# A change to a kernel

A Trainium2 kernel in raw Bass. Each change is traced through the code before it is run; then its result is given, and at the end why.

## The inputs

From the reference program:

~~~python
kernel_name = 'mk_macaron_d2_jaxref_r8_792da3'
~~~

The reference program's inputs, by name, type and shape:

~~~text
L0_attn_x: float32 [1, 2048, 128]
L0_attn_wq: float32 [128, 128]
L0_attn_wk: float32 [128, 128]
L0_attn_wv: float32 [128, 128]
L0_attn_wo: float32 [128, 128]
L0_attn_bo: float32 [128]
L0_ffn_Wr: float32 [8, 128]
L0_ffn_W1: float32 [8, 128, 512]
L0_ffn_b1: float32 [8, 512]
L0_ffn_Wo: float32 [512, 128]
L0_ffn_bo: float32 [128]
L0_ffn_gamma: float32 [128]
L0_ffn_beta: float32 [128]
L1_attn_W: float32 [384, 128]
L1_attn_b: float32 [384]
L1_ffn_W1: float32 [512, 128]
L1_ffn_b1: float32 [512]
L1_ffn_W2: float32 [128, 512]
L1_ffn_b2: float32 [128]
~~~

## The kernel

This version passes the check below. Parts that the changes do not touch are left out, as marked.

~~~python
from contextlib import ExitStack
import concourse.bass as bass
from concourse import mybir
F32 = mybir.dt.float32
BF16 = mybir.dt.bfloat16
F16 = mybir.dt.float16
I32 = mybir.dt.int32
ALU = mybir.AluOpType
ACT = mybir.ActivationFunctionType
AX = mybir.AxisListType
P = 128
T = 2048
D = 128
NB = T // P
CH = 512
NCH = T // CH
BPC = CH // P
H = 16
DH = D // H
G = 4
NG = H // G
SCALE = float(DH) ** -0.5
E = 8
HID = 512
HT = HID // P
# ... lines 26 to 31 stand in the diff
COLS = P // SLOT
MAX_ROW = TERMS * DH
MAX_PARTS = 2
MAX_UNIT = 16384.0
VW = 32
# ... lines 37 to 39 left out
    def on(self, engine):
        self.engine = engine
        return self
# ... lines 43 to 46 left out
    def wait(self):
        if self.count:
            self.engine.wait_ge(self.semaphore, self.count)
def macaron_layers(nc, x_in, wq, wk, wv, wo, bo, wr, w1, b1, wo2, bo2, gamma, beta,
# ... lines 51 to 54 left out
    def sb(name, shape, dt=F32):
        if name not in buffers:
            buffers[name] = stack.enter_context(nc.sbuf_tensor(name, shape, dt))
        return buffers[name]
    def sem(name):
        names[0] += 1
        return stack.enter_context(nc.semaphore(f"{name}_{names[0]}"))
    with stack:
        blk = stack.enter_context(nc.Block())
        psum = stack.enter_context(nc.psum_tensor("psum", [P, 8, CH], F32))
        x_res = sb("x_res", [P, NB, D])
        ident = sb("ident", [P, P])
        ident_bf = sb("ident_bf", [P, P], BF16)
        later_keys = sb("later_keys", [P, P], BF16)
        ones_mat = sb("ones_mat", [P, P])
        xn = sb("xn", [P, NB, D])
        xn_t = sb("xn_t", [P, T])
        hidden = sb("hidden", [P, 2, HT, CH])
        parts = sb("parts", [P, 8 * 2 * CH], F16)
        x_plus = sb("x_plus", [P, NB, D])
        q_slots = sb("q_slots", [P, NG, T], F16)
        k_slots = sb("k_slots", [P, H, T], F16)
# ... lines 77 to 84 left out
        qk_bias, fb1_col = bias_cols[:, 0:2], bias_cols[:, 2:2 + HT]
        wr_t = sb("wr_t", [P, E])
# ... lines 87 to 93 stand in the diff
        beta_half = sb("beta_half", [P, D])
        rank = sb("rank", [P, E])
# ... lines 96 to 102 stand in the diff
        out_dram = out[0].rearrange("(b p) d -> p b d", p=P)
        class NormScratch:
            def __init__(self, name):
                self.stats = sb(f"{name}_stats", [P, NB, 6])
                self.mean_var = sb(f"{name}_mean_var", [P, NB, 2])
                self.v = sb(f"{name}_v", [P, NB])
                self.rstd = sb(f"{name}_rstd", [P, NB])
                self.tmp = sb(f"{name}_tmp", [P, NB])
        def norm_stats(dve, own, s, src, b0, n):
            own.wait()
            for b in range(b0, b0 + n):
                own(dve.bn_stats(s.stats[:, b, :], src[:, b, :]))
            own.wait()
            for b in range(b0, b0 + n):
                own(dve.bn_aggr(s.mean_var[:, b, :], s.stats[:, b, :]))
            own.wait()
# ... lines 119 to 133 left out
        def norm_apply(dve, s, dst, src, b):
            return dve.tensor_scalar(dst[:, b, :], src[:, b, :], s.mean_var[:, b, 0:1], s.rstd[:, b:b + 1],
                                     ALU.subtract, ALU.mult)
        def bcast_blocks(tile2d, n):
            return tile2d[:, :].rearrange("p (a d) -> p a d", a=1).broadcast_to([P, n, D])
# ... lines 139 to 147 stand in the diff
                    norm_apply(dve, scratch, xn, x_res, b).then_inc(self.ready, 1)
        class Projection:
            V_BANK = 3
            def __init__(self, w_qkv, biased, norms, order):
                self.w_qkv, self.biased, self.norms, self.order = w_qkv, biased, norms, order
                self.xnt_psum, self.xnt_ready = sem("xnt_psum"), sem("xnt_ready")
                self.proj_done, self.hi_ready, self.lo_ready = sem("proj_done"), sem("hi_ready"), sem("lo_ready")
# ... lines 155 to 164 left out
            def transposes(self, pe, n):
                self.norms.wait(pe, self.order[n])
                if n >= 2:
                    pe.wait_ge(self.xnt_ready, n)
                for i in range(BPC):
                    last = pe.transpose(self.t_bank(n)[:, i * P:(i + 1) * P], xn[:, self.order[n] * BPC + i, :], ident[:, :])
                last.then_inc(self.xnt_psum, 1)
# ... lines 172 to 219 left out
        def expert_layer(first, order, given, norms, next_norms, released=None, following=None):
            s1, s2 = NormScratch("norm"), NormScratch("norm_out")
            x_parts = parts[:, 0:4 * CH].rearrange("p (n r t) -> p n r t", n=2, r=2)
            logit = sb("logit", [P, BPC, E])
            top = sb("top", [P, BPC])
            tied = sb("tied", [P, BPC, E])
            onehot = sb("onehot", [P, NB, NPART, E], BF16)
            onehot_t = sb("onehot_t", [NPART * E, 2, CH], BF16)
# ... lines 228 to 231 left out
            MASK_BANKS, DOWN_BANK, PREP_BANK = 4, 6, 7
            xnt_psum, xhi_ready, xnt_ready = sem("xnt_psum"), sem("xhi_ready"), sem("xnt_ready")
            xlo_ready = sem("xlo_ready")
            logits_done, onehot_ready = sem("logits_done"), sem("onehot_ready")
            oht_psum, oht_ready = sem("oht_psum"), sem("oht_ready")
            mask_psum, mask_ready, xmask_ready = sem("mask_psum"), sem("mask_ready"), sem("xmask_ready")
            expert_mm, experts_done = sem("expert_mm"), sem("experts_done")
            gelu_done, down_done, y_ready = sem("gelu_done"), sem("down_done"), sem("y_ready")
            pool_pre = sem("pool_pre")
            if first:
                x_loaded = [sem(f"x_loaded{n}") for n in range(2)]
                w1_loaded = [sem(f"w1_loaded{n}") for n in range(2)]
# ... lines 244 to 251 stand in the diff
                w1_in = q_slots[:, :, :].rearrange("p a t -> p (a t)").bitcast(F32).rearrange("p (e i) -> p e i", e=E)
                taken = [0]
# ... lines 254 to 264 left out
                wmax = sb("wmax", [P, 3])
                wmax_col = sb("wmax_col", [P, 1])
                wmax_row = sb("wmax_row", [1, 1])
# ... lines 268 to 270 left out
                qk_max = sb("qk_max", [P, 3])
                qk_max_row = sb("qk_max_row", [3, 1])
                qk_max_diag = sb("qk_max_diag", [3, 3])
# ... lines 274 to 281 stand in the diff
                    return bass.AP(tensor=ap.tensor, offset=ap.offset, ap=[[0, P], [1, ap.shape[0]]])
                @blk.sync
                def _(sp):
                    w1_dram = w1.rearrange("e d i -> d e i")
                    sp.dma_start(x_res[:, 0:BPC, :], x_dram[:, 0:BPC, :]).then_inc(x_loaded[0], 16)
                    sp.dma_start(w1_in[:, 0:E // 2, :], w1_dram[:, 0:E // 2, :]).then_inc(w1_loaded[0], 16)
# ... lines 288 to 291 left out
                    for dst, src in ((bo2_bc[:, :], row(bo2)),
# ... lines 293 to 297 left out
                                     (col_in[2:2 + HT, :], fb1.rearrange("(t p) -> t p", p=P)),
                                     (w_qkv0[:, 0, :], wq), (w_qkv0[:, 1, :], wk), (w_qkv0[:, 2, :], wv),
# ... lines 300 to 305 stand in the diff
                    sp.dma_start(slot_dram[0][:, TERMS, :, :],
                                 k_slots[:, 1, :]).then_inc(rest_rows_stored, 16)
                    sp.dma_start(slot_dram[1][:, TERMS, MAX_PARTS:DH, :],
                                 k_slots[0:H * (DH - MAX_PARTS), 1, :]).then_inc(rest_rows_stored, 16)
                    sp.dma_start(slot_dram[1][:, TERMS, 0:MAX_PARTS, :],
                                 k_slots[0:H * MAX_PARTS, 0, :]).then_inc(rest_rows_stored, 16)
                    sp.wait_ge(rest_rows_stored, 16 * 3)
                    sp.wait_ge(b1_moved, 16 * NPART)
                    sp.wait_ge(later_loaded, 16 * N_LATER)
            @blk.tensor
            def _(pe):
                def transposes(n):
                    norms.wait(pe, order[n])
                    if n >= 1:
                        pe.wait_ge(oht_ready, n)
                    for i in range(BPC):
                        last = pe.transpose(psum[:, PREP_BANK, i * P:(i + 1) * P], xn[:, order[n] * BPC + i, :], ident[:, :])
                    last.then_inc(xnt_psum, 1)
# ... lines 324 to 330 stand in the diff
                    last.then_inc(logits_done, 1)
                def choices(n):
                    pe.wait_ge(onehot_ready, n + 1)
# ... lines 334 to 361 left out
                def biases(n):
                    pe.wait_ge(oht_ready, n + 1)
# ... lines 364 to 370 stand in the diff
                    if n >= 1:
                        pe.wait_ge(y_ready, n)
# ... lines 373 to 376 left out
                    for i in range(BPC):
                        for t in range(HT):
                            last = pe.matmul(psum[:, DOWN_BANK, i * D:(i + 1) * D],
                                             hidden[:, n % 2, t, i * P:(i + 1) * P], wo2_sb[:, t, :],
                                             start=(t == 0), stop=(t == HT - 1))
                    last.then_inc(down_done, 1)
# ... lines 383 to 396 stand in the diff
                    pe.matmul(psum[:, PREP_BANK, 0:2], ones_mat[:, :], abs_sum[:, :], start=True, stop=True)
# ... lines 398 to 400 left out
                    last.then_inc(total_ready, 1)
# ... lines 402 to 413 stand in the diff
                    pe.wait_ge(oht_ready, NCH)
# ... lines 415 to 499 left out
            def _(pool):
                if first:
# ... lines 502 to 508 left out
                    pool.affine_select(out=ident_bf[:, :], in_=ident_bf[:, :], compare_op=ALU.not_equal, fill=1.0,
                                       base=0, pattern=[[-1, P]], channel_multiplier=1).then_inc(masks_done, 1)
                    pool.affine_select(out=later_keys[:, :], in_=later_keys[:, :], compare_op=ALU.is_ge, fill=NEG,
                                       base=0, pattern=[[1, P]], channel_multiplier=-1).then_inc(masks_done, 1)
                    pool.iota(rank[:, :], pattern=[[-1, E]], base=E, channel_multiplier=0,
                              allow_small_or_imprecise_dtypes=True).then_inc(masks_done, 1)
# ... lines 515 to 520 stand in the diff
                    lo, hi = order[n] * BPC, (order[n] + 1) * BPC
                    norms.wait(pool, order[n])
                    pool.tensor_tensor(x_plus[:, lo:hi, :], xn[:, lo:hi, :], bcast_blocks(bo2_bc, BPC),
                                       ALU.add).then_inc(pool_pre, 1)
                    pool.tensor_tensor(x_res[:, lo:hi, :], x_res[:, lo:hi, :], bcast_blocks(beta_half, BPC),
                                       ALU.add).then_inc(pool_pre, 1)
            @blk.vector
            def _(dve):
# ... lines 529 to 538 left out
                    def per_block(ap):
                        return ap.rearrange("p (b a) -> p b a", a=1).broadcast_to([P, BPC, E])
# ... lines 541 to 577 left out
                def scale_of_w1():
                    own(dve.memset(wmax[:, :], 0.0))
                    own.wait()
                    for half in range(2):
                        dve.wait_ge(w1_loaded[half], 16)
                        own(dve.tensor_reduce(wmax[:, half:half + 1], w1_in[:, half * E // 2:(half + 1) * E // 2, :],
                                              axis=AX.XY, op=ALU.max, apply_absolute_value=True))
# ... lines 585 to 598 stand in the diff
                                          ALU.arith_shift_right))
                    own.wait()
# ... lines 601 to 653 left out
                def qk_scales(part):
                    if part == 0:
                        own(dve.memset(qk_max[:, :], 0.0))
                        own.wait()
                        own(dve.tensor_reduce(qk_max[:, 0:1], w_qkv0[:, 0:2, :], axis=AX.XY, op=ALU.max,
                                              apply_absolute_value=True))
# ... lines 660 to 674 stand in the diff
                        own(dve.tensor_tensor(qk_scale[:, 1:2], qk_scale[:, 1:2], psum[:, PREP_BANK, P + 2:P + 3],
                                              ALU.max))
# ... lines 677 to 701 left out
                for k in range(NCH * E):
# ... lines 703 to 734 left out
                        qk_scales(0)
                    if first and n == 3 and e in (2, 4):
# ... lines 737 to 742 stand in the diff
            x_parts = parts[:, 0:4 * CH].rearrange("p (n r t) -> p n r t", n=2, r=2)
            up_done, relu_done, down_done = sem("up_done"), sem("relu_done"), sem("down_done")
            pool_pre, x_ready, stored = sem("pool_pre"), sem("x_ready"), sem("stored")
# ... lines 746 to 754 left out
                def down(n):
                    if n >= 2:
                        pe.wait_ge(x_ready, n - 1)
                    pe.wait_ge(relu_done, HT * (n + 1))
                    for i in range(BPC):
                        for t in range(HT):
                            last = pe.matmul(psum[:, 6 + n % 2, i * D:(i + 1) * D],
                                             hidden[:, n % 2, t, i * P:(i + 1) * P], tw2_t[:, t, :],
                                             start=(t == 0), stop=(t == HT - 1))
                    last.then_inc(down_done, 1)
# ... lines 765 to 806 left out
            def _(pool):
                for n in range(NCH):
                    lo, hi = order[n] * BPC, (order[n] + 1) * BPC
                    norms.wait(pool, order[n])
                    pool.tensor_tensor(x_plus[:, lo:hi, :], x_res[:, lo:hi, :], bcast_blocks(fb2_half, BPC),
                                       ALU.add).then_inc(pool_pre, 1)
# ... lines 813 to 815 left out
                def low_part(n):
                    dve.wait_ge(hi_ready, n + 1)
                    dve.scalar_tensor_tensor(out=x_parts[:, n % 2, 1, :], in0=psum[:, 4 + n % 2, :], scalar=X_SCALE,
                                             in1=x_parts[:, n % 2, 0, :], op0=ALU.mult,
                                             op1=ALU.subtract).then_inc(lo_ready, 1)
# ... lines 821 to 842 left out
            def _(sp):
                if last_layer:
                    for n in range(NCH):
                        lo, hi = order[n] * BPC, (order[n] + 1) * BPC
                        sp.wait_ge(x_ready, n + 1)
                        sp.dma_start(out_dram[:, lo:hi, :], x_res[:, lo:hi, :]).then_inc(stored, 16)
                    sp.wait_ge(stored, 16 * NCH)
# ... lines 850 to 900 left out
        def attention_layer(proj, layer, projected, given, next_norms, next_given, released):
# ... lines 902 to 1182 left out
            def _(pool):
                for n in range(1, NCH):
                    pool.wait_ge(parts_stored[n % 2], 16 * 2 * TERMS * (n // 2 + 1))
                    for h in range(G):
                        load_k_rows(pool, proj.order[n], h).then_inc(k_landed[proj.order[n] - 1], 16)
            @blk.sync
            def _(sp):
# ... lines 1190 to 1215 left out
                for i in range(4):
                    sp.wait_ge(negmax_landed[i], 16 * MAX_PARTS * len(STEPS[i::4]))
            return ring_read, len(ring_no)
# ... lines 1219 to 1230 stand in the diff
        'L0_ffn_b1', 'L0_ffn_Wo', 'L0_ffn_bo', 'L0_ffn_gamma', 'L0_ffn_beta', 'L1_attn_W', 'L1_attn_b', 'L1_ffn_W1',
        'L1_ffn_b1', 'L1_ffn_W2', 'L1_ffn_b2']
# ... lines 1233 to 1248 left out
~~~

## The check

Each version is built for the chip and then run in the instruction-level simulator with its race detector on. The run must end, and the outputs must be finite and agree with the reference within bounds. A version can fail by a data race, a semaphore race, a deadlock, NaN or inf, wrong values, a read of memory that it has not written, or a refusal by the build. The simulator fills memory that was never written with NaN and refuses most reads of bytes that still belong to an earlier tile. The race detector takes semaphore waits and drains, with what follows from them, as order. Queue order serves between TensorE's matmuls and transposes, except in the row-tile case below; on another engine it does not order a compute instruction's write after an earlier compute instruction's read, whatever the distance. It also counts as data races, when nothing orders them, two engines on one PSUM bank and 32-partition quadrant, reads included; two matmuls from different row tiles of one tiling mode into one bank and quadrant; and two Pool instructions in which different Q7 cores both read or both write the same 16 partitions, the cores being counted from each operand's start partition. A wait on an engine's compute instruction covers its earlier compute instructions. Most reads of SBUF or PSUM bytes last written under another tensor's name are refused, padding included.

## Change 1, to the kernel above

~~~diff
--- before.py
+++ after.py
@@ -26,6 +26,9 @@
 X_SCALE = 4096.0
 NEG = -1.0e30
 NPART = 3
+TILES = 24
+TGROUPS = TILES // BPC
+assert TILES >= NB + E - 1
 TERMS = 3
 Q_PARTS, K_PARTS = (0, 1, 0), (0, 0, 1)
 SLOT = 32
@@ -87,7 +90,7 @@
         w1_parts = sb("w1_parts", [P, E, 2, HID], F16)
         w1_scale = sb("w1_scale", [P, 1])
         unscale = sb("unscale", [P, 1])
-        b1_parts = sb("b1_parts", [NPART * E, HID], BF16)
+        b1_parts = sb("b1_parts", [P, HID], BF16)
         wo2_sb = sb("wo2_sb", [P, HT, D])
         bo2_bc = sb("bo2_bc", [P, D])
         gamma_half = sb("gamma_half", [P, D])
@@ -96,7 +99,15 @@
         tw1_t = sb("tw1_t", [P, HT, P], F16)
         tw2_t = sb("tw2_t", [P, HT, D])
         fb2_half = sb("fb2_half", [P, D])
+        ones_bf = sb("ones_bf", [P, P], BF16)
+        earlier = sb("earlier", [P, P], BF16)
+        region_rows = sb("region_rows", [P, E], BF16)
+        tile_rank = sb("tile_rank", [P, TILES])
+        expert_no = sb("expert_no", [P, 1])
+        expert_rows = sb("expert_rows", [E, NPART * E])
+        tile_experts = sb("tile_experts", [P, TILES], BF16)
         dve_chain = Chain(sem("dve_own"))
+        sorting_set = sem("sorting_set")
         qk_scaled = sem("qk_scaled")
         slot_dram = [nc.dram_tensor(f"{n}_rows", [H, TERMS + 1, DH, T], F16, kind="Internal").ap() for n in ("q", "k")]
         x_dram = x_in[0].rearrange("(b p) d -> p b d", p=P)
@@ -139,9 +150,12 @@
         class Norms:
             def __init__(self, name, order):
                 self.ready, self.order = sem(name), order
+                self.arrived = None
             def wait(self, engine, chunk):
                 engine.wait_ge(self.ready, BPC * (self.order.index(chunk) + 1))
             def make(self, dve, own, scratch, chunk):
+                if self.arrived:
+                    dve.wait_ge(self.arrived[chunk], 16 * BPC)
                 norm_stats(dve, own, scratch, x_res, chunk * BPC, BPC)
                 norm_rstd(dve, own, scratch, 1e-5, chunk * BPC, BPC)
                 for b in range(chunk * BPC, (chunk + 1) * BPC):
@@ -244,8 +258,8 @@
                 router_loaded, later_loaded = sem("router_loaded"), sem("later_loaded")
                 N_LATER = 16
                 masks_zeroed, masks_done, slots_set = sem("masks_zeroed"), sem("masks_done"), sem("slots_set")
-                wmax_ready, wmax_turned, wmax_one, wmax_all = sem("wmax_ready"), sem("wmax_turned"), sem("wmax_one"), sem("wmax_all")
-                wr_turned, wr_ready, w1_split = sem("wr_turned"), sem("wr_ready"), sem("w1_split")
+                weights_on_pe, weights_on_dve = sem("weights_on_pe"), sem("weights_on_dve")
+                w1_split = sem("w1_split")
                 b1_split_ready, b1_moved = sem("b1_split_ready"), sem("b1_moved")
                 sums_ready, total_ready, tern_ready, tern_turned, tern_copied = (
                     sem("sums_ready"), sem("total_ready"), sem("tern_ready"), sem("tern_turned"), sem("tern_copied"))
@@ -274,8 +288,7 @@
                 qk_scale = sb("qk_scale", [P, 2])
                 qk_exponent = sb("qk_exponent", [P, 2])
                 qk_unscale = sb("qk_unscale", [P, 2])
-                qk_max_ready, qk_max_turned, qk_diag_ready, qk_max_all = (
-                    sem("qk_max_ready"), sem("qk_max_turned"), sem("qk_diag_ready"), sem("qk_max_all"))
+                qk_on_pe, qk_on_dve = sem("qk_on_pe"), sem("qk_on_dve")
                 rest_rows_stored = sem("rest_rows_stored")
             if first:
                 def row(ap):
@@ -300,6 +313,7 @@
                                      (wo_sb[:, :], wo), (bo_bc[:, :], row(bo)), (bv_bc[:, :], row(ab[2 * D:3 * D]))):
                         sp.dma_start(dst, src).then_inc(later_loaded, 16)
                     sp.wait_ge(b1_split_ready, 1)
+                    sp.wait_ge(sorting_set, 2)
                     for r in range(NPART):
                         sp.dma_start(b1_parts[r * E:(r + 1) * E, :], b1_split[:, r, :]).then_inc(b1_moved, 16)
                     sp.wait_ge(slots_set, 2)
@@ -324,7 +338,7 @@
                 def logits(n):
                     pe.wait_ge(xnt_ready, n + 1)
                     if first and n == 0:
-                        pe.wait_ge(wr_ready, 1)
+                        pe.wait_ge(weights_on_dve, 2)
                     for i in range(BPC):
                         last = pe.matmul(psum[:, PREP_BANK, i * E:(i + 1) * E], xn_t[:, n * CH + i * P:n * CH + (i + 1) * P],
                                          wr_t[:, :], start=True, stop=True)
@@ -364,7 +378,7 @@
                     if first and n == 0:
                         pe.wait_ge(b1_moved, 16 * NPART)
                     for t in range(HT):
-                        pe.matmul(psum[:, t, :], b1_parts[:, t * P:(t + 1) * P], onehot_t[:, n % 2, :],
+                        pe.matmul(psum[:, t, :], b1_parts[0:NPART * E, t * P:(t + 1) * P], onehot_t[:, n % 2, :],
                                   start=False, stop=True).then_inc(experts_done, 1)
                 def down(n):
                     pe.wait_ge(gelu_done, HT * (n + 1))
@@ -383,14 +397,14 @@
                 def weights_max():
                     pe.wait_ge(masks_done, 5)
                     pe.wait_ge(router_loaded, 32)
-                    pe.transpose(psum[:, 1, 0:E], wr_in, ident[0:E, 0:E]).then_inc(wr_turned, 1)
+                    pe.transpose(psum[:, 1, 0:E], wr_in, ident[0:E, 0:E]).then_inc(weights_on_pe, 1)
                     transposes(0)
-                    pe.wait_ge(wmax_ready, 1)
-                    pe.transpose(psum[0:1, 0, 0:P], wmax_col[:, :], ident[:, :]).then_inc(wmax_turned, 1)
+                    pe.wait_ge(weights_on_dve, 1)
+                    pe.transpose(psum[0:1, 0, 0:P], wmax_col[:, :], ident[:, :]).then_inc(weights_on_pe, 1)
                     logits(0)
-                    pe.wait_ge(wmax_one, 1)
+                    pe.wait_ge(weights_on_dve, 3)
                     pe.matmul(psum[:, 0, P:P + 1], ones_mat[0:1, :], wmax_row[:, :], start=True,
-                              stop=True).then_inc(wmax_all, 1)
+                              stop=True).then_inc(weights_on_pe, 1)
                 def other_weights_a():
                     pe.wait_ge(oht_ready, 3)
                     pe.wait_ge(sums_ready, 2)
@@ -402,12 +416,12 @@
                 def qk_scales(part):
                     if part == 0:
                         pe.wait_ge(tern_copied, 1)
-                        pe.wait_ge(qk_max_ready, 1)
-                        pe.transpose(psum[0:3, PREP_BANK, 0:P], qk_max[:, :], ident[:, :]).then_inc(qk_max_turned, 1)
+                        pe.wait_ge(qk_on_dve, 1)
+                        pe.transpose(psum[0:3, PREP_BANK, 0:P], qk_max[:, :], ident[:, :]).then_inc(qk_on_pe, 1)
                     else:
-                        pe.wait_ge(qk_diag_ready, 1)
+                        pe.wait_ge(qk_on_dve, 2)
                         pe.matmul(psum[:, PREP_BANK, P:P + 3], ones_mat[0:3, :], qk_max_diag[:, :], start=True,
-                                  stop=True).then_inc(qk_max_all, 1)
+                                  stop=True).then_inc(qk_on_pe, 1)
                 def other_weights_b():
                     pe.wait_ge(tern_ready, 2)
                     pe.wait_ge(y_ready, 2)
@@ -515,6 +529,23 @@
                     pool.memset(k_slots[:, :, :].rearrange("p h t -> p (h t)").bitcast(I32), 0).then_inc(slots_set, 1)
                     pool.wait_ge(slots_set, 1)
                     pool.memset(k_slots[0:H * MAX_PARTS, 0, :], MAX_UNIT).then_inc(slots_set, 1)
+                    pool.memset(b1_parts[:, :], 0.0).then_inc(sorting_set, 1)
+                    pool.memset(tile_experts[:, :], 0.0).then_inc(sorting_set, 1)
+                    pool.memset(ones_bf[:, :], 1.0).then_inc(sorting_set, 1)
+                    pool.memset(earlier[:, :], 1.0).then_inc(sorting_set, 1)
+                    pool.memset(region_rows[:, :], 0.0).then_inc(sorting_set, 1)
+                    pool.iota(tile_rank[:, :], pattern=[[1, TILES]], base=0, channel_multiplier=0,
+                              allow_small_or_imprecise_dtypes=True).then_inc(sorting_set, 1)
+                    pool.iota(expert_no[:, :], pattern=[[0, 1]], base=0, channel_multiplier=1,
+                              allow_small_or_imprecise_dtypes=True).then_inc(sorting_set, 1)
+                    pool.wait_ge(masks_done, 5)
+                    for r in range(NPART):
+                        pool.tensor_copy(expert_rows[:, r * E:(r + 1) * E], ident[0:E, 0:E]).then_inc(sorting_set, 1)
+                    pool.wait_ge(sorting_set, 7 + NPART)
+                    pool.affine_select(out=earlier[:, :], in_=earlier[:, :], compare_op=ALU.is_gt, fill=0.0,
+                                       base=0, pattern=[[1, P]], channel_multiplier=-1).then_inc(sorting_set, 1)
+                    pool.iota(region_rows[0:1, :], pattern=[[T, E]], base=0, channel_multiplier=0,
+                              allow_small_or_imprecise_dtypes=True).then_inc(sorting_set, 1)
                     pool.wait_ge(later_loaded, 16 * N_LATER)
                     pool.wait_ge(sums_ready, 2)
                 for n in range(NCH):
@@ -585,14 +616,14 @@
                     dve.wait_ge(router_loaded, 32)
                     own(dve.tensor_reduce(wmax[0:E, 2:3], b1_in, axis=AX.X, op=ALU.max, apply_absolute_value=True))
                     own.wait()
-                    dve.tensor_reduce(wmax_col[:, :], wmax[:, :], axis=AX.X, op=ALU.max).then_inc(wmax_ready, 1)
-                    dve.wait_ge(wr_turned, 1)
-                    dve.tensor_copy(wr_t[:, :], psum[:, 1, 0:E]).then_inc(wr_ready, 1)
-                    dve.wait_ge(wmax_turned, 1)
-                    dve.tensor_reduce(wmax_row[:, :], psum[0:1, 0, 0:P], axis=AX.X, op=ALU.max).then_inc(wmax_one, 1)
+                    dve.tensor_reduce(wmax_col[:, :], wmax[:, :], axis=AX.X, op=ALU.max).then_inc(weights_on_dve, 1)
+                    dve.wait_ge(weights_on_pe, 1)
+                    dve.tensor_copy(wr_t[:, :], psum[:, 1, 0:E]).then_inc(weights_on_dve, 1)
+                    dve.wait_ge(weights_on_pe, 2)
+                    dve.tensor_reduce(wmax_row[:, :], psum[0:1, 0, 0:P], axis=AX.X, op=ALU.max).then_inc(weights_on_dve, 1)
                     rest_of_x(0)
                     choose(0)
-                    dve.wait_ge(wmax_all, 1)
+                    dve.wait_ge(weights_on_pe, 3)
                     own(dve.tensor_scalar(wmax_col[:, :], psum[:, 0, P:P + 1], 2.0 ** -100, None, ALU.max))
                     own.wait()
                     own(dve.tensor_scalar(exponent[:, :].bitcast(I32), wmax_col[:, :].bitcast(I32), 23, None,
@@ -660,15 +691,15 @@
                         own(dve.tensor_reduce(qk_max[:, 1:2], w_qkv1[:, 0:2, :], axis=AX.XY, op=ALU.max,
                                               apply_absolute_value=True))
                         dve.tensor_reduce(qk_max[:, 2:3], bias_cols[:, 0:2], axis=AX.X, op=ALU.max,
-                                          apply_absolute_value=True).then_inc(qk_max_ready, 1)
+                                          apply_absolute_value=True).then_inc(qk_on_dve, 1)
                     elif part == 1:
-                        dve.wait_ge(qk_max_turned, 1)
+                        dve.wait_ge(qk_on_pe, 1)
                         own(dve.tensor_reduce(qk_max_row[:, :], psum[0:3, PREP_BANK, 0:P], axis=AX.X, op=ALU.max))
                         own.wait()
                         dve.tensor_scalar(qk_max_diag[:, :], ident[0:3, 0:3], qk_max_row[:, 0:1], None,
-                                          ALU.mult).then_inc(qk_diag_ready, 1)
+                                          ALU.mult).then_inc(qk_on_dve, 1)
                     else:
-                        dve.wait_ge(qk_max_all, 1)
+                        dve.wait_ge(qk_on_pe, 2)
                         own(dve.tensor_scalar(qk_scale[:, :], psum[:, PREP_BANK, P:P + 2], float(D), 2.0 ** -30,
                                               ALU.mult, ALU.max))
                         own.wait()
@@ -737,6 +768,337 @@
                         qk_scales(e // 2)
                 finish(NCH - 1)
             return y_ready, NCH
+        region_dram = nc.dram_tensor("expert_regions", [E * T, D], F32, kind="Internal").ap()
+        sorted_dram = nc.dram_tensor("sorted_rows", [TILES * P, D], F32, kind="Internal").ap()
+        def sorted_expert_layer(order, given, norms, next_norms, next_given, released):
+            s1, s2 = NormScratch("norm"), NormScratch("norm_out")
+            x_parts = parts[:, 0:4 * CH].rearrange("p (n r t) -> p n r t", n=2, r=2)
+            x_sorted = q_slots[:, :, :].rearrange("p g t -> p (g t)").bitcast(F32)[:, 0:TILES * D].rearrange(
+                "p (k d) -> p k d", d=D)
+            logit = sb("logit", [P, BPC, E])
+            top = sb("top", [P, BPC])
+            tied = sb("tied", [P, BPC, E])
+            onehot = sb("onehot", [P, NB, NPART, E], BF16)
+            before = sb("before", [P, E], BF16)
+            chunk_sum = sb("chunk_sum", [P, E])
+            place_f = sb("place_f", [P, NB])
+            place = sb("place", [P, NB], I32)
+            back_e = sb("back_e", [P, NB, E])
+            back_f = sb("back_f", [P, NB])
+            back = sb("back", [P, NB], I32)
+            tiles_i = sb("tiles_i", [E, 2], I32)
+            tiles_bf = sb("tiles_bf", [E, 1], BF16)
+            first_tile = sb("first_tile", [E, 2])
+            tile_shift = sb("tile_shift", [E, 1])
+            shift_diag = sb("shift_diag", [E, E])
+            from_first = sb("from_first", [E, TILES])
+            tile_choice = sb("tile_choice", [E, TILES])
+            tile_f = sb("tile_f", [1, TILES])
+            tile_i = sb("tile_i", [1, 2, TILES], I32)
+            T_BANKS, DOWN_BANK, LOGIT_BANK, RANK_BANK = 4, 6, 7, 6
+            xnt_psum, xnt_ready, logits_done = sem("xnt_psum"), sem("xnt_ready"), sem("logits_done")
+            onehot_ready, ranked, placed, counted = sem("onehot_ready"), sem("ranked"), sem("placed"), sem("counted")
+            table_psum, table_step, table_ready, back_ready = (
+                sem("table_psum"), sem("table_step"), sem("table_ready"), sem("back_ready"))
+            scattered = sem("scattered")
+            group_moved = [sem(f"group_moved{n}") for n in range(TGROUPS)]
+            LANDED, STORED = 16 * BPC, 16 * BPC + 16
+            sorted_psum, hi_ready, lo_ready = sem("sorted_psum"), sem("hi_ready"), sem("lo_ready")
+            experts_done, gelu_done, down_done = sem("experts_done"), sem("gelu_done"), sem("down_done")
+            joined, y_ready, y_normed, y_scaled = sem("joined"), sem("y_ready"), sem("y_normed"), sem("y_scaled")
+            arrived = [sem(f"rows_arrived{c}") for c in range(NCH)]
+            beta_added = sem("beta_added")
+            next_norms.arrived = arrived
+            def slots_of_group(n):
+                return (n % NCH) * BPC, (n % NCH + 1) * BPC
+            count_psum, first_psum, back_psum = psum[0:E, 0, 0:1], psum[0:E, 1, 0:1], psum[:, 7, 0:E]
+            expert_psum, shift_psum = psum[0:1, 2, 0:TILES], psum[0:1, 2, TILES:2 * TILES]
+            choice_psum = psum[0:NPART * E, 2, 2 * TILES:3 * TILES]
+            @blk.tensor
+            def _(pe):
+                def transposes(n):
+                    norms.wait(pe, order[n])
+                    if n >= 2:
+                        pe.wait_ge(xnt_ready, n - 1)
+                    for i in range(BPC):
+                        last = pe.transpose(psum[:, T_BANKS + n % 2, i * P:(i + 1) * P], xn[:, order[n] * BPC + i, :],
+                                            ident[:, :])
+                    last.then_inc(xnt_psum, 1)
+                def logits(n):
+                    pe.wait_ge(xnt_ready, n + 1)
+                    for i in range(BPC):
+                        last = pe.matmul(psum[:, LOGIT_BANK, i * E:(i + 1) * E],
+                                         xn_t[:, n * CH + i * P:n * CH + (i + 1) * P], wr_t[:, :], start=True, stop=True)
+                    last.then_inc(logits_done, 1)
+                def ranks(n):
+                    pe.wait_ge(onehot_ready, n + 1)
+                    if n == 0:
+                        pe.wait_ge(sorting_set, 9 + NPART)
+                    for i in range(BPC):
+                        out_i = psum[:, RANK_BANK, i * E:(i + 1) * E]
+                        pe.matmul(out_i, ones_bf[:, :], region_rows[:, :], start=True, stop=False)
+                        if n:
+                            pe.matmul(out_i, ones_bf[:, :], before[:, :], start=False, stop=False)
+                        for j in range(i):
+                            pe.matmul(out_i, ones_bf[:, :], onehot[:, n * BPC + j, 0, :], start=False, stop=False)
+                        last = pe.matmul(out_i, earlier[:, :], onehot[:, n * BPC + i, 0, :], start=False, stop=True)
+                    last.then_inc(ranked, 1)
+                def tile_table():
+                    pe.wait_ge(counted, 1)
+                    pe.matmul(count_psum, before[:, :], ones_bf[:, 0:1], start=True, stop=True).then_inc(table_psum, 1)
+                    pe.wait_ge(table_step, 1)
+                    pe.matmul(first_psum, earlier[0:E, 0:E], tiles_bf[:, :], start=True,
+                              stop=True).then_inc(table_psum, 1)
+                    pe.wait_ge(table_step, 2)
+                    pe.matmul(expert_psum, expert_no[0:E, :], tile_choice[:, :], start=True, stop=True)
+                    pe.matmul(shift_psum, tile_shift[:, :], tile_choice[:, :], start=True, stop=True)
+                    pe.matmul(choice_psum, expert_rows[:, :], tile_choice[:, :], start=True,
+                              stop=True).then_inc(table_psum, 1)
+                    pe.wait_ge(table_step, 3)
+                    pe.matmul(back_psum, ones_mat[0:E, :], shift_diag[:, :], start=True, stop=True).then_inc(table_psum, 1)
+                def sorted_transposes(n):
+                    pe.wait_ge(group_moved[n], LANDED)
+                    if n < 2:
+                        pe.wait_ge(xnt_ready, NCH)
+                    else:
+                        pe.wait_ge(lo_ready, n - 1)
+                    for i in range(BPC):
+                        last = pe.transpose(psum[:, T_BANKS + n % 2, i * P:(i + 1) * P], x_sorted[:, n * BPC + i, :],
+                                            ident[:, :])
+                    last.then_inc(sorted_psum, 1)
+                def experts(n):
+                    if n == 0:
+                        pe.wait_ge(table_ready, 2)
+                    chosen = [pe.value_load(tile_i[0:1, 0, n * BPC + i:n * BPC + i + 1], min_val=0, max_val=E - 1)
+                              for i in range(BPC)]
+                    pe.wait_ge(lo_ready, n + 1)
+                    for t in range(HT):
+                        if n >= 1:
+                            pe.wait_ge(gelu_done, HT * (n - 1) + t + 1)
+                        pe.matmul(psum[:, t, :], b1_parts[:, t * P:(t + 1) * P],
+                                  tile_experts[:, n * BPC:(n + 1) * BPC].rearrange("p (k a) -> p k a", a=1).broadcast_to(
+                                      [P, BPC, P]), start=True, stop=False)
+                        for i in range(BPC):
+                            for wp, xp in ((0, 0), (0, 1), (1, 0)):
+                                weights = w1_parts[:, bass.ds(chosen[i], 1), wp, t * P:(t + 1) * P]
+                                last = pe.matmul(psum[:, t, i * P:(i + 1) * P], weights.rearrange("p a i -> p (a i)"),
+                                                 x_parts[:, n % 2, xp, i * P:(i + 1) * P], start=False,
+                                                 stop=(i, wp) == (BPC - 1, 1))
+                        last.then_inc(experts_done, 1)
+                def down(n):
+                    pe.wait_ge(gelu_done, HT * (n + 1))
+                    if n >= 1:
+                        pe.wait_ge(y_ready, n)
+                    for i in range(BPC):
+                        for t in range(HT):
+                            last = pe.matmul(psum[:, DOWN_BANK, i * D:(i + 1) * D],
+                                             hidden[:, n % 2, t, i * P:(i + 1) * P], wo2_sb[:, t, :],
+                                             start=(t == 0), stop=(t == HT - 1))
+                    last.then_inc(down_done, 1)
+                pe.wait_ge(*released)
+                transposes(0)
+                logits(0)
+                for n in range(NCH):
+                    if n + 1 < NCH:
+                        transposes(n + 1)
+                    ranks(n)
+                    if n + 1 < NCH:
+                        logits(n + 1)
+                tile_table()
+                sorted_transposes(0)
+                for n in range(TGROUPS):
+                    experts(n)
+                    if n + 1 < TGROUPS:
+                        sorted_transposes(n + 1)
+                    if n >= 1:
+                        down(n - 1)
+                down(TGROUPS - 1)
+            @blk.scalar
+            def _(act):
+                def high_part(n):
+                    act.wait_ge(sorted_psum, n + 1)
+                    if n >= 2:
+                        act.wait_ge(experts_done, HT * (n - 1))
+                    act.activation(x_parts[:, n % 2, 0, :], psum[:, T_BANKS + n % 2, :], ACT.Copy,
+                                   scale=X_SCALE).then_inc(hi_ready, 1)
+                for n in range(NCH):
+                    act.wait_ge(xnt_psum, n + 1)
+                    act.copy(xn_t[:, n * CH:(n + 1) * CH], psum[:, T_BANKS + n % 2, :]).then_inc(xnt_ready, 1)
+                high_part(0)
+                for n in range(TGROUPS):
+                    for t in range(HT):
+                        act.wait_ge(experts_done, n * HT + t + 1)
+                        if n >= 2:
+                            act.wait_ge(down_done, n - 1)
+                        act.activation(hidden[:, n % 2, t, :], psum[:, t, :], ACT.Gelu,
+                                       scale=unscale[:, 0:1]).then_inc(gelu_done, 1)
+                        if t == 0 and n + 1 < TGROUPS:
+                            high_part(n + 1)
+            @blk.gpsimd
+            def _(pool):
+                def join(n):
+                    lo, hi = slots_of_group(n)
+                    pool.wait_ge(group_moved[n], LANDED)
+                    if n >= NCH:
+                        pool.wait_ge(y_normed, n - NCH + 1)
+                    pool.tensor_tensor(x_plus[:, lo:hi, :], x_sorted[:, n * BPC:(n + 1) * BPC, :], bcast_blocks(bo2_bc, BPC),
+                                       ALU.add).then_inc(joined, 1)
+                def scale(n):
+                    lo, hi = slots_of_group(n)
+                    pool.wait_ge(y_normed, n + 1)
+                    pool.tensor_tensor(xn[:, lo:hi, :], xn[:, lo:hi, :], bcast_blocks(gamma_half, BPC),
+                                       ALU.mult).then_inc(y_scaled, 1)
+                for n in range(NCH):
+                    lo, hi = order[n] * BPC, (order[n] + 1) * BPC
+                    norms.wait(pool, order[n])
+                    pool.tensor_tensor(x_res[:, lo:hi, :], x_res[:, lo:hi, :], bcast_blocks(beta_half, BPC),
+                                       ALU.add).then_inc(beta_added, 1)
+                    pool.wait_ge(placed, n + 1)
+                    for i in range(BPC):
+                        b = n * BPC + i
+                        pool.indirect_dma_start(out=region_dram, out_offset=bass.IndirectOffsetOnAxis(place[:, b:b + 1], 0),
+                                                in_=xn[:, lo + i, :], in_offset=None).then_inc(scattered, 16)
+                join(0)
+                join(1)
+                for n in range(TGROUPS):
+                    scale(n)
+                    if n + 2 < TGROUPS:
+                        join(n + 2)
+                pool.wait_ge(back_ready, 1)
+                pool.wait_ge(beta_added, NCH)
+                for n in range(TGROUPS):
+                    pool.wait_ge(group_moved[n], STORED)
+                for c in next_norms.order:
+                    for i in range(BPC):
+                        b = order.index(c) * BPC + i
+                        pool.indirect_dma_start(out=x_res[:, c * BPC + i, :], out_offset=None, in_=sorted_dram,
+                                                in_offset=bass.IndirectOffsetOnAxis(back[:, b:b + 1], 0),
+                                                compute_op=ALU.add).then_inc(arrived[c], 16)
+            @blk.vector
+            def _(dve):
+                own = dve_chain.on(dve)
+                def choose(n):
+                    def per_block(ap):
+                        return ap.rearrange("p (b a) -> p b a", a=1).broadcast_to([P, BPC, E])
+                    dve.wait_ge(logits_done, n + 1)
+                    own(dve.tensor_copy(logit[:, :, :], psum[:, LOGIT_BANK, 0:BPC * E].rearrange(
+                        "p (b e) -> p b e", e=E)))
+                    own.wait()
+                    own(dve.tensor_reduce(top[:, :], logit[:, :, :], axis=AX.X, op=ALU.max))
+                    own.wait()
+                    own(dve.tensor_tensor(tied[:, :, :], logit[:, :, :], per_block(top[:, :]), ALU.is_ge))
+                    own.wait()
+                    rank_b = rank[:, :].rearrange("p (a e) -> p a e", a=1).broadcast_to([P, BPC, E])
+                    own(dve.tensor_tensor(tied[:, :, :], tied[:, :, :], rank_b, ALU.mult))
+                    own.wait()
+                    own(dve.tensor_reduce(top[:, :], tied[:, :, :], axis=AX.X, op=ALU.max))
+                    own.wait()
+                    own(dve.tensor_tensor(onehot[:, n * BPC:(n + 1) * BPC, 0, :], tied[:, :, :], per_block(top[:, :]),
+                                          ALU.is_equal))
+                    own.wait()
+                    dve.sem_inc(onehot_ready, 1)
+                def take_places(n):
+                    blocks = slice(n * BPC, (n + 1) * BPC)
+                    dve.wait_ge(ranked, n + 1)
+                    own(dve.tensor_tensor(tied[:, :, :], psum[:, RANK_BANK, 0:BPC * E].rearrange(
+                        "p (b e) -> p b e", e=E), onehot[:, blocks, 0, :], ALU.mult))
+                    own.wait()
+                    own(dve.tensor_reduce(place_f[:, blocks], tied[:, :, :], axis=AX.X, op=ALU.add))
+                    own.wait()
+                    dve.tensor_copy(place[:, blocks], place_f[:, blocks]).then_inc(placed, 1)
+                    own(dve.tensor_reduce(chunk_sum[:, :], onehot[:, blocks, 0, :].rearrange("p b e -> p e b"), axis=AX.X,
+                                          op=ALU.add))
+                    own.wait()
+                    if n == 0:
+                        own(dve.tensor_copy(before[:, :], chunk_sum[:, :]))
+                    else:
+                        own(dve.tensor_tensor(before[:, :], before[:, :], chunk_sum[:, :], ALU.add))
+                    own.wait()
+                def tile_table():
+                    dve.sem_inc(counted, 1)
+                    dve.wait_ge(table_psum, 1)
+                    own(dve.tensor_scalar(tiles_i[:, 0:1], count_psum, float(P - 1), None, ALU.add))
+                    own.wait()
+                    own(dve.tensor_scalar(tiles_i[:, 1:2], tiles_i[:, 0:1], 7, None, ALU.arith_shift_right))
+                    own.wait()
+                    dve.tensor_copy(tiles_bf[:, :], tiles_i[:, 1:2]).then_inc(table_step, 1)
+                    dve.wait_ge(table_psum, 2)
+                    own(dve.tensor_copy(first_tile[:, 0:1], first_psum))
+                    own.wait()
+                    own(dve.tensor_tensor(first_tile[:, 1:2], first_tile[:, 0:1], tiles_i[:, 1:2], ALU.add))
+                    own(dve.scalar_tensor_tensor(out=tile_shift[:, :], in0=expert_no[0:E, :], scalar=float(NB),
+                                                 in1=first_tile[:, 0:1], op0=ALU.mult, op1=ALU.subtract))
+                    own(dve.tensor_scalar(from_first[:, :], tile_rank[0:E, :], first_tile[:, 0:1], None, ALU.is_ge))
+                    own.wait()
+                    dve.scalar_tensor_tensor(out=tile_choice[:, :], in0=tile_rank[0:E, :], scalar=first_tile[:, 1:2],
+                                             in1=from_first[:, :], op0=ALU.is_lt, op1=ALU.mult).then_inc(table_step, 1)
+                    dve.tensor_scalar(shift_diag[:, :], ident[0:E, 0:E], tile_shift[:, 0:1], float(-P), ALU.mult,
+                                      ALU.mult).then_inc(table_step, 1)
+                    dve.wait_ge(table_psum, 3)
+                    own(dve.tensor_tensor(tile_f[:, :], shift_psum, tile_rank[0:1, :], ALU.add))
+                    own.wait()
+                    dve.tensor_scalar(tile_i[:, 1, :], tile_f[:, :], float(P), None, ALU.mult).then_inc(table_ready, 1)
+                    own(dve.tensor_copy(tile_i[:, 0, :], expert_psum))
+                    own.wait()
+                    dve.tensor_copy(tile_experts[0:NPART * E, :], choice_psum).then_inc(table_ready, 1)
+                def ways_back():
+                    dve.wait_ge(table_psum, 4)
+                    own(dve.tensor_tensor(back_e[:, :, :], onehot[:, :, 0, :],
+                                          back_psum.rearrange("p (a e) -> p a e", a=1).broadcast_to([P, NB, E]), ALU.mult))
+                    own.wait()
+                    own(dve.tensor_reduce(back_f[:, :], back_e[:, :, :], axis=AX.X, op=ALU.add))
+                    own.wait()
+                    dve.tensor_tensor(back[:, :], back_f[:, :], place_f[:, :], ALU.add).then_inc(back_ready, 1)
+                def low_part(n):
+                    dve.wait_ge(hi_ready, n + 1)
+                    dve.scalar_tensor_tensor(out=x_parts[:, n % 2, 1, :], in0=psum[:, T_BANKS + n % 2, :], scalar=X_SCALE,
+                                             in1=x_parts[:, n % 2, 0, :], op0=ALU.mult,
+                                             op1=ALU.subtract).then_inc(lo_ready, 1)
+                def finish(n):
+                    lo, hi = slots_of_group(n)
+                    dve.wait_ge(down_done, n + 1)
+                    dve.wait_ge(joined, n + 1)
+                    dve.tensor_tensor(x_plus[:, lo:hi, :], psum[:, DOWN_BANK, :].rearrange("p (b d) -> p b d", d=D),
+                                      x_plus[:, lo:hi, :], ALU.add).then_inc(y_ready, 1)
+                    dve.wait_ge(y_ready, n + 1)
+                    norm_stats(dve, own, s2, x_plus, lo, BPC)
+                    norm_rstd(dve, own, s2, 1e-12, lo, BPC)
+                    if n == 0:
+                        dve.wait_ge(scattered, 16 * NB)
+                    if n >= NCH:
+                        dve.wait_ge(group_moved[n - NCH], STORED)
+                    for b in range(lo, hi):
+                        last = norm_apply(dve, s2, xn, x_plus, b)
+                        if b < hi - 1:
+                            own(last)
+                    last.then_inc(y_normed, 1)
+                for n in range(NCH):
+                    if n >= given:
+                        norms.make(dve, own, s1, order[n])
+                    choose(n)
+                    take_places(n)
+                tile_table()
+                ways_back()
+                low_part(0)
+                for n in range(TGROUPS):
+                    if n + 1 < TGROUPS:
+                        low_part(n + 1)
+                    finish(n)
+                for c in next_norms.order[:next_given]:
+                    next_norms.make(dve, own, s1, c)
+            @blk.sync
+            def _(sp):
+                sp.wait_ge(table_ready, 1)
+                sp.wait_ge(scattered, 16 * NB)
+                for k in range(TILES):
+                    start = sp.value_load(tile_i[0:1, 1, k:k + 1], min_val=0, max_val=E * T - P)
+                    sp.dma_start(x_sorted[:, k, :], region_dram[bass.ds(start, P), :]).then_inc(group_moved[k // BPC], 16)
+                for n in range(TGROUPS):
+                    lo, hi = slots_of_group(n)
+                    sp.wait_ge(y_scaled, n + 1)
+                    sp.dma_start(sorted_dram[n * CH:(n + 1) * CH, :].rearrange("(k p) d -> p k d", p=P),
+                                 xn[:, lo:hi, :]).then_inc(group_moved[n], 16)
+            return y_ready, TGROUPS
         def ternary_layer(last_layer, order, given, norms, next_norms, released, following=None):
             s1 = NormScratch("norm")
             xnt_psum, hi_ready, lo_ready = sem("xnt_psum"), sem("hi_ready"), sem("lo_ready")
@@ -1219,12 +1581,12 @@
         UP, DOWN = (0, 1, 2, 3), (3, 2, 1, 0)
         BETWEEN, TURNING = (3, 2, 0, 1), (0, 3, 1, 2)
         orders = (UP, UP, BETWEEN, TURNING, TURNING, DOWN)
-        norms = [Norms(f"xn_ready{i}", order) for i, order in enumerate((UP, UP, BETWEEN, BETWEEN, TURNING, DOWN))]
+        norms = [Norms(f"xn_ready{i}", order) for i, order in enumerate((UP, UP, BETWEEN, TURNING, TURNING, DOWN))]
         projections = {1: Projection(w_qkv0, False, norms[1], orders[1]), 4: Projection(w_qkv1, True, norms[4], orders[4])}
         released = expert_layer(True, orders[0], 0, norms[0], norms[1], following=projections[1])
         released = attention_layer(projections[1], 0, True, 3, norms[2], 2, released)
-        released = expert_layer(False, orders[2], 2, norms[2], norms[3], released)
-        released = ternary_layer(False, orders[3], 3, norms[3], norms[4], released, projections[4])
+        released = sorted_expert_layer(orders[2], 2, norms[2], norms[3], 1, released)
+        released = ternary_layer(False, orders[3], 1, norms[3], norms[4], released, projections[4])
         released = attention_layer(projections[4], 1, False, 3, norms[5], 2, released)
         ternary_layer(True, orders[5], 2, norms[5], None, released)
 _INS = ['L0_attn_x', 'L0_attn_wq', 'L0_attn_wk', 'L0_attn_wv', 'L0_attn_wo', 'L0_attn_bo', 'L0_ffn_Wr', 'L0_ffn_W1',
~~~

### Trace

1. Hunks in order.
- Constants TILES=24, TGROUPS=6, assert 24 >= 16+8-1=23.
- `b1_parts` grows from [24, HID] to [P, HID] BF16.
- New persistent tiles `ones_bf`, `earlier`, `region_rows`, `tile_rank`, `expert_no`, `expert_rows`, `tile_experts`; semaphore `sorting_set`.
- `Norms.arrived`, with a wait of 16*BPC in `make`.
- Semaphores merged: `weights_on_pe`, `weights_on_dve`, `qk_on_pe`, `qk_on_dve`.
- SP waits `sorting_set` 2 before the `b1_parts` DMAs; `biases` slices `b1_parts[0:24]`.
- Pool set-up gains memsets, iotas, copies and an affine_select.
- New `sorted_expert_layer`: PSUM banks 0-7, two DRAM tensors, `x_sorted` over `q_slots`.
- norms[3] uses TURNING; the ternary layer has given=1.

2. Merged semaphores. PE increments `weights_on_pe` at wr transpose (1), wmax transpose (2), matmul (3); DVE waits 1, 2, 3. DVE increments `weights_on_dve` at wmax_col (1), wr_t (2), wmax_row (3); PE waits 1, 2, 3. One engine makes each set of increments, in order. PE's second increment follows its wait for 1, and DVE's second follows `weights_on_pe` 1. DVE's increment 2 does not wait for PE's wait at 1, but the semaphore is monotone and in-order completion gives the meaning. The qk pair runs 1, 2 likewise. These close.

3. `sorting_set` on Pool: seven set-up instructions increment it (b1_parts, tile_experts, ones_bf, earlier, region_rows, tile_rank, expert_no), three copies make 10, then `wait_ge(sorting_set, 7 + NPART)`=10, then two more make 12. PE waits `9 + NPART`=12. SP waits 2, so `b1_parts` is zeroed. Does SP's value 2 certainly mean the first two instructions? All increments are from Pool, and a wait on an instruction covers earlier ones. `affine_select` on `earlier` follows the wait. `region_rows[0:1]` iota follows the memset and wait. Do Pool instructions conflict across Q7 cores? Operands all start at partition 0, so cores match. The copies read `ident[0:E, 0:E]` after masks_done 5.

4. Could SP's added wait deadlock? Pool's new lines wait `masks_done` 5 and its own 10 only, before `later_loaded`. `wait_ge(slots_set, 2)` on SP comes after and is supplied. No cycle appears.

5. Values. `region_rows[0, e]`=2048e; up to 14336=7·2048, exact in BF16. `ones_bf` times `region_rows` sums only row 0, giving 2048e in each partition. `before[p, e]` counts per partition over chunks, at most 16, exact. `earlier[k, m]`: affine value m-k > 0 keeps 1, else 0, the strict prefix. place = 2048e + rank, at most 16383, exact in FP32. The order over n is processing order; `onehot` block n*BPC+i matches xn block lo+i, and `place[:, b]` matches.

6. Accumulation in RANK_BANK 6: four groups at columns i*8, each with start=True on its first matmul, completed one after another. Each start clears bits of the bank, but previous groups are finished. This closes. In `experts`, one start=True bias matmul covers all 512 columns, then start=False adds. K=128 with `b1_parts` rows 24.. zero and `tile_experts` rows 24.. zero.

7. Tile table. count_psum: `before.T @ ones` gives a count per expert on partitions 0..7. `tiles_i[:, 0:1]` = count+127 as int; shift by 7. `first_psum` = `earlier[0:8,0:8].T @ tiles`, the exclusive prefix, bank 1. tile_choice = (rank < first+tiles)·(rank >= first). tile_shift = 16e - first. expert_psum, shift_psum and choice_psum use bank 2, columns 0-23, 24-47, 48-71; none accumulates. start k = (k + shift)·128 = 2048e + (k-first)·128. For unused tiles the choice is all zero: expert 0, start = k·128, at most 23·128=2944, in bounds. `E*T - P`=16256 is the largest legal start.

8. Does a region load read DRAM never written? `region_dram` is [16384, 128] and the scatter writes only 2048 rows: expert e's rows 2048e..2048e+count-1. The tile load takes whole 128-row tiles: `sp.dma_start(x_sorted[:, k, :], region_dram[bass.ds(start, P), :])`. A partial last tile reads rows past count. With 8 experts the counts are not multiples of 128, so unwritten rows are read. `nc.dram_tensor("expert_regions", ..., kind="Internal")` is made once and no line zeroes it; Pool's new memsets touch only SBUF tiles, and the SP stores in the first layer go to `slot_dram`. Unused tiles 23 and above also read rows k·128, such as 2944, which lies in expert 1's region, perhaps unwritten. The memory never written is NaN-filled by the simulator.

9. Would that NaN spread to real tokens? `x_sorted` is transposed on PE: `in.T @ identity` with a NaN row. As a matmul by identity, the contraction runs over the partition (token) dimension: out[d, t] = sum_p x[p, d]·I[p, t]. NaN·0 would spread NaN over all tokens of the block unless the transpose is a pure move. The Trainium skill's TensorE page describes a transpose mode, which may move values exactly. Even with a pure move, `x_parts`, expert matmul columns and gelu carry NaN in the padded columns, and `sorted_dram` receives NaN rows that `back` never reads. So outputs could survive, but NaN exists on the way, and the check names a read of memory not written as a failure.

10. Rest of the layer. `x_sorted` overlays `q_slots` of 4·2048·2=16384 bytes; 24·128·4=12288 fits. A read under the same name `q_slots` is consistent. The first write follows `scattered` 256, which follows norms and PE's `released` through `placed`, so attention's q reads are ordered through released, as far as printed.

11. PSUM banks 6 and 7. `back_psum` uses bank 7 and `down(n)` bank 6. Does the count matmul in bank 0 meet a reader? `experts(0)` waits `table_ready` 2. Does bank 7's back matmul meet the logit reads? `counted` follows all of them. First `down(0)` in bank 6 follows take_places(3). `ranks(n+1)` overwrites bank 6 after `onehot_ready` n+2, which DVE raises in choose(n+1), after take_places(n) reads with `own.wait()`. `logits(n+1)` into bank 7 is after ranks(n), which waited `onehot_ready` n+1, after the logit copy. These close.

12. `group_moved[n]`: four loads give 64, the store gives 80. The store waits `y_scaled`, which depends on `joined` and thus LANDED, so no mixing. `xn` overwrites wait on `scattered` and STORED. The x_res gather-add waits `beta_added`, and DVE norm reads precede `norms.wait` increments. Pool's `beta_added` writes follow norm_apply's reads.

13. `experts` loads four registers per group by `pe.value_load` after `table_ready`; SP loads 24 in sequence. The Trainium skill does not say how many registers a queue may hold. SP waits only `table_ready` 1, which follows `tile_i[:, 1, :]`. This closes as an ordering matter.

14. Weighing. The riskiest fact is the partial-tile read of `region_dram` in step 8: it occurs on every schedule unless all counts are multiples of 128, and no printed line initializes the rows. The simulator either refuses at the load DMA or flags NaN at that load or the first compute on it. The forecast is failure, met first at the tile loads, with the form either an unwritten read or NaN; the fill with NaN in the check makes the propagated NaN the more likely report.

Verdict before the run: it produces NaN or inf (chance of passing: 15 in 100).

### Result

The version deadlocked.

~~~text
DeadlockException: Deadlock detected!
simulate(): machine quiescent with 20 timeline(s) still parked — deadlock:
  core 0 I-11470: parked on SemWait { wait: SyncWait { sync_type: semaphore, id: 105, ant_name: Some("xn_ready2_6"), wait_mode: sem_ge_imm, wait_value: Some(12), wait_reg: None }, receive_overhead_ns: 12 }
  core 0 I-13415: parked on SemWait { wait: SyncWait { sync_type: semaphore, id: 183, ant_name: Some("xnt_psum_84"), wait_mode: sem_ge_imm, wait_value: Some(3), wait_reg: None }, receive_overhead_ns: 8 }
  core 0 I-13519: parked on SemWait { wait: SyncWait { sync_type: semaphore, id: 188, ant_name: Some("placed_89"), wait_mode: sem_ge_imm, wait_value: Some(2), wait_reg: None }, receive_overhead_ns: 8 }
  core 0 I-13683: parked on SemWait { wait: SyncWait { sync_type: semaphore, id: 187, ant_name: Some("ranked_88"), wait_mode: sem_ge_imm, wait_value: Some(2), wait_reg: None }, receive_overhead_ns: 7 }
[cut]
~~~

## Trying a fix

The printed part of the message is cut after four of 20 timelines. It shows waits for `xn_ready2` 12, `xnt_psum` 3, `placed` 2 and `ranked` 2. `xn_ready2` 12 is the third chunk's norms, which PE needs in `transposes(2)`. With `given` 2, DVE makes that chunk only at n=2, after `take_places(1)`, which waits for `ranked` 2. PE raises that in `ranks(1)`, but the new loop calls `transposes(n + 1)` before `ranks(n)`, so PE and DVE wait for each other. ACT (`xnt_psum` 3) and Pool (`placed` 2) only follow. A repair can issue `ranks(n)` before anything that needs the next chunk's norms. Swapping the PE calls does this without moving DVE's work, and serves n=2 as well, where `transposes(3)` would meet the same cycle.

~~~diff
--- before.py
+++ after.py
@@ -900,8 +900,7 @@
                 logits(0)
                 for n in range(NCH):
+                    ranks(n)
                     if n + 1 < NCH:
                         transposes(n + 1)
-                    ranks(n)
-                    if n + 1 < NCH:
                         logits(n + 1)
                 tile_table()
~~~

`ranks(1)` now needs only `onehot_ready` 2, so `ranked` 2 frees DVE to make the third chunk before PE waits for it; the fourth follows alike. Banks 6 and 7 keep their order of writes and reads. The swap adds no count or space. What the deadlock hid weighs more: the tile loads read rows of `region_dram` that no scatter wrote, and the ternary layer now starts with one given chunk over partly left-out code. Chance of passing: 40 in 100.

The patched version produced NaN or inf.

~~~text
NonfiniteError: expert_regions has 3328 nan elements, 20.3125%
~~~

### A second try, on top of the first

The first fault is gone: the run passes the old cycle and reaches the tile loads, where a fault that the deadlock hid shows. Step 8 of the trace had found it. The message counts 3328 NaN elements, 20.3125% of 16384, which is one 128 by 128 tile: 26 rows of D=128 that no scatter wrote. The scatters write T=2048 rows of E * T=16384, yet each load takes P whole rows, and an unused tile takes rows k * 128. A repair can put finite rows everywhere in `region_dram` before the scatters. Zeroing `x_sorted` would not help, since the load itself reads NaN. SP in the first layer fits: it already stores the zeros of `k_slots[:, 1, :]` to DRAM and waits for them, before attention reuses `k_slots`.

~~~diff
--- before.py
+++ after.py
@@ -325,4 +325,9 @@
                                  k_slots[0:H * MAX_PARTS, 0, :]).then_inc(rest_rows_stored, 16)
                     sp.wait_ge(rest_rows_stored, 16 * 3)
+                    zero_rows = k_slots[:, :, :].rearrange("p h t -> p (h t)").bitcast(F32)[:, T // 2:T]
+                    for i in range(2 * E):
+                        sp.dma_start(region_dram[i * T // 2:(i + 1) * T // 2, :].rearrange("(p r) d -> p (r d)", p=P),
+                                     zero_rows).then_inc(rest_rows_stored, 16)
+                    sp.wait_ge(rest_rows_stored, 16 * (3 + 2 * E))
                     sp.wait_ge(b1_moved, 16 * NPART)
                     sp.wait_ge(later_loaded, 16 * N_LATER)
~~~

Sixteen stores of 128 by 1024 FP32 zeros cover all 16384 rows, so no tile load meets NaN. Their increments follow the wait for 48, so they cannot fill that count, and no semaphore or SBUF space is added. The scatters come after SP's wait for 304 only through the attention layer, whose likely ordering rests on left-out lines. Zero rows must also pass `norm_rstd`, and the ternary layer with one given chunk has yet to run; both weigh against a pass. Chance of passing: 60 in 100.

The patched version passed the check.

The passing run confirms that with both patches the cycle is gone and the tile loads meet no NaN; it was not run on a chip. Both faults are cured. The second is shown only as the check counts it: `back` names no padding row, so the runs do not show whether a chip's outputs would have depended on those rows. The first patch gives up issuing `transposes(n + 1)` ahead of `ranks(n)`; making norms before `take_places(n)` was another place to mend. That SP's waits end before attention reuses `k_slots`, and before the scatters, rests on left-out lines, so the second try's flat statement about `k_slots` is partly a guess.

## Why change 1 failed

Two rules decide the case. Each engine takes its stream in order, so a wait whose increment stands behind the cycle is never met; this comes from the code and the first message. A chip would hang too: the Trainium skill's page on debugging hangs names an unsatisfiable set of semaphore waits as a usual cause. Before the change there was no `ranked` semaphore, so VectorE had no such wait to pass before making the next norms.

The second rule is the check's: memory that was never written holds NaN, and a load of whole tiles needs every row written, padding included. Before the change there was no `region_dram` and no load from it.

The trace in hindsight. No step ran the main loops of TensorE and VectorE against each other. Step 4 asked about deadlock only for `sorting_set`. Step 11 used `ranks(n+1)`, `choose(n+1)` and `take_places(n)` to order bank 6, assuming each would be reached, and passed over `transposes(n + 1)` standing before `ranks(n)`. Writing trip n = 1 for both engines with `given` = 2 would have shown that TensorE needs 12 norms while VectorE has made 8.

Step 8's finding about unwritten `region_dram` rows is sound, and the second run bears it out. Step 14 wrongly called that fault the first met, since the deadlock comes before any tile load. Step 9 asked how far NaN would spread; the second run names the region itself, so it does not settle that. Step 8 also placed unused tiles at "23 and above"; between 16 and 23 tiles are used, so unused ones may begin at 16.

To carry over. When a new layer has one engine run a chunk ahead of another, write out both instruction streams for the first trip whose input was not made beforehand (here n + 1 = `given`), and check that no wait's increment stands, in the other engine's stream, behind a wait that the first engine can supply only later.
